# A change to a kernel

A Trainium2 kernel in raw Bass. Each change is traced through the code before it is run; then its result is given, and at the end why.

## The inputs

The reference program's inputs, by name, type and shape:

~~~text
x: float32 [32, 128, 128]
ctx_1024: float32 [32, 128, 128]
mask_Bx1xSxS2_ff0: float32 [32, 1, 128, 128]
mask_Bx1xSxS2_ik1: int32 [32, 1, 128, 128]
L0_xattn_wo_w: float32 [128, 128]
L0_xattn_wo_b: float32 [128]
L0_ffn_Wr: float32 [128, 8]
L0_ffn_br: float32 [8]
L0_ffn_W1: float32 [8, 128, 512]
L0_ffn_b1: float32 [8, 512]
L0_ffn_W2: float32 [8, 512, 128]
L0_ffn_b2: float32 [8, 128]
L1_xattn_wq: float32 [128, 128]
L1_xattn_wk: float32 [128, 128]
L1_xattn_wv: float32 [128, 128]
L1_xattn_wo: float32 [128, 128]
L1_xattn_bq: float32 [128]
L1_xattn_bk: float32 [128]
L1_xattn_bv: float32 [128]
L1_xattn_bo: float32 [128]
L1_ffn_clip_x: float32 [1]
L1_ffn_clip_down: float32 [1]
L1_ffn_w_gate: float32 [352, 128]
L1_ffn_w_up: float32 [352, 128]
L1_ffn_w_down: float32 [128, 352]
L2_xattn_Wq: float32 [128, 128]
L2_xattn_bq: float32 [128]
L2_xattn_Wk: float32 [128, 128]
L2_xattn_bk: float32 [128]
L2_xattn_Wv: float32 [128, 128]
L2_xattn_bv: float32 [128]
L2_xattn_Wo: float32 [128, 128]
L2_xattn_bo: float32 [128]
L2_ffn_slot_init: float32 [64, 128]
L2_ffn_slot_scale: float32 [64, 1]
L2_ffn_w1: float32 [64, 256]
L2_ffn_b1: float32 [64]
L2_ffn_w2: float32 [64, 64]
L2_ffn_b2: float32 [64]
L2_ffn_gru_wih: float32 [384, 128]
L2_ffn_gru_whh: float32 [384, 128]
L2_ffn_gru_bih: float32 [384]
L2_ffn_gru_bhh: float32 [384]
L2_ffn_wv: float32 [128, 128]
L2_ffn_bv: float32 [128]
L2_ffn_wo: float32 [128, 128]
L2_ffn_bo: float32 [128]
L2_ffn_tau: float32 [1]
L3_xattn_Wq: float32 [128, 1024]
L3_xattn_Wkv: float32 [128, 2048]
L3_xattn_Wout: float32 [1024, 128]
L3_xattn_bout: float32 [128]
L3_ffn_sw1: float32 [128, 256]
L3_ffn_sw2: float32 [128, 256]
L3_ffn_sw3: float32 [256, 128]
L3_ffn_ew1: float32 [8, 128, 256]
L3_ffn_ew2: float32 [8, 128, 256]
L3_ffn_ew3: float32 [8, 256, 128]
L3_ffn_rw: float32 [128, 8]
L3_ffn_rb: float32 [8]
~~~

## The kernel

This version passes the check below. Parts that the changes do not touch are left out, as marked.

~~~python
from contextlib import ExitStack
import concourse.bass as bass
import numpy as np
from concourse import mybir
F32 = mybir.dt.float32
BF16 = mybir.dt.bfloat16
F16 = mybir.dt.float16
I32 = mybir.dt.int32
ALU = mybir.AluOpType
ACT = mybir.ActivationFunctionType
AX = mybir.AxisListType.X
RMAX = bass.bass_isa.ReduceOp.max
P = 128
B, S, D = 32, 128, 128
G = 4
NG = B // G
T = G * S
H = 16
DH = D // H
DH3 = 64
IC3 = H * DH3 // P
BLK = 8
NU = G * H // BLK
E0, HID0 = 8, 512
C0 = HID0 // P
E3, HID3 = 8, 256
C3 = HID3 // P
FF1 = 352
CH1 = [(0, 128), (128, 128), (256, 96)]
NC1 = len(CH1)
SLOTS, TOPS, HR = 64, 8, 64
EPS = 1e-5
MAGIC = 1.5 * 2.0 ** 23
QMAX = 127.0
NEG = -1.0e30
W_COLS = [("ident", 128), ("wo0", 128), ("wr0", E0), ("b2_0", 128),
          ("wq1", 128), ("wk1", 128), ("wv1", 128), ("wo1", 128), ("bq1", 1), ("bk1", 1),
          ("wq2", 128), ("wk2", 128), ("wv2", 128), ("wo2p", 512), ("bq2", 1), ("bk2", 1),
          ("w1x", HR), ("w1m", HR), ("w2s", SLOTS), ("b1s", 1), ("wih", 3 * D), ("whh", 3 * D),
          ("wvs", 128), ("wos", 128), ("slot", 128), ("slot_scale", 1), ("rw3", E3),
          ("hm", 4), ("hms", 4), ("below", E0 * E0)]
R_COLS = [("br0", E0), ("wo_b0", D), ("bv1", D), ("bo1", D), ("bv2", D), ("bo2", D), ("b2s", SLOTS),
          ("bih", 3 * D), ("bhh", 3 * D), ("bvs", D), ("bos", D), ("bout3", D), ("rb3", E3),
          ("clip_x", 1), ("clip_down", 1), ("tau", 1)]
def places(cols):
    at, out = 0, {}
    for name, n in cols:
        out[name] = (at, n)
        at += n
    return out, at
W_AT, W_N = places(W_COLS)
R_AT, R_N = places(R_COLS)
NT = 2 * T // P + E0 - 1
NQ = (NT + 3) // 4
PB = 2 * G
NP = NG // 2
NT0 = 2 * PB * S // P + E0 - 1
NQ0 = (NT0 + 3) // 4
NWS = 4
WT0 = 2 * HID0 + C0
TURN = NWS * WT0
TURN_BACK = TURN + NT0 * D
BACK = TURN_BACK + 12 * D
CONST = BACK + 2 * G * D
RANK_CONST = P + 24 + 8
GATE_T = CONST + RANK_CONST
INDEX = GATE_T + T
BIG0 = INDEX + 64 * NP
WT3 = 3 * HID3
NW3 = 4
SHARED = 4 * IC3 * D
SLOTS3 = SHARED + WT3
# ... lines 73 to 77 left out
def build(nc, x_d, ctx_d, ctxT_d, mask0_d, mask1_d, w_d, r_d, rank_d, we0_d, we3_d, big3_d, wg_d, wu_d, wd_d, out_d):
    with ExitStack() as stack:
        def sb(name, shape, dt=F32):
            return stack.enter_context(nc.sbuf_tensor(name, shape, dt))
        def sem(name):
            return stack.enter_context(nc.semaphore(name))
        x_all = sb("x_all", [P, B, D])
        h_all = sb("h_all", [P, NG * NC1, T])
        big = sb("big", [P, max(BIG0, BIG3)])
        w = sb("w", [P, W_N])
        rows = sb("rows", [P, R_N])
# ... lines 89 to 94 left out
        identb = sb("identb", [P, P], BF16)
        ones = sb("ones", [P, P])
        half = sb("half", [P, G])
        sc = sb("sc", [P, 16])
        hmax = sb("hmax", [P, NG * NC1])
        ymax = sb("ymax", [P, NG])
        crz = sb("crz", [P, 2 * D])
        hn_c = sb("hn_c", [P, D])
        hs_c = sb("hs_c", [P, D])
        hsT = sb("hsT", [P, P])
        smean = sb("smean", [P, 1])
        c1 = sb("c1", [P, 1])
        xg = sb("xg", [P, G, D])
        xm = sb("xm", [P, G, D])
        yTm = sb("yTm", [P, T])
        spare = sb("spare", [P, 2, T])
        ctxT = sb("ctxT", [P, T])
        mask1i = sb("mask1i", [P, G, S], I32)
        y = sb("y", [P, G, D])
        yT = sb("yT", [P, T])
        qT = sb("qT", [P, T])
        qm = sb("qm", [P, 4, T])
        kT = sb("kT", [P, T])
        r0 = sb("r0", [P, G, D])
        va = sb("va", [P, G, H, DH + 1])
        pb = sb("pb", [P, 2, BLK * S])
        pt = sb("pt", [P, 2, BLK * S])
        ctx = spare[:, 0, :].rearrange("p (b d) -> p b d", b=G)
        mask0 = spare[:, 1, :].rearrange("p (b k) -> p b k", b=G)
        u3 = spare
        mask1 = mask1i[:, :, :].bitcast(F32)
        ou = sb("ou", [P, 2 * S])
        rc = sb("rc", [P, BLK])
        sums = sb("sums", [P, 2 * BLK])
        rcs = sb("rcs", [P, 2 * BLK])
        nm = sb("nm", [P, 2, BLK])
        o = sb("o", [P, G, D])
        oT = sb("oT", [P, T])
        hT = sb("hT", [P, 8, T])
        lg = sb("lg", [P, G, E0])
        cmp_a = sb("cmp_a", [P, G, E0 * E0])
        cmp_b = sb("cmp_b", [P, G, E0 * E0])
        sel_z = sb("sel_z", [P, PB + 1, E0])
        gates = sb("gates", [P, PB, E0])
        gs = sb("gs", [P, 4 * G])
        ps = stack.enter_context(nc.psum_tensor("ps", [P, 8, 512], F32))
        def W(name, p=P):
            a, n = W_AT[name]
            return w[0:p, a:a + n]
        def R(name):
            a, n = R_AT[name]
            return rows[:, a:a + n]
        def row_bcast(name, n):
            return R(name).unsqueeze(1).to_broadcast([P, n, R_AT[name][1]])
        def tiles(k, n=D):
            return ps[:, k, 0:G * n].rearrange("p (b n) -> p b n", b=G)
        ident = W("ident")
        ws0 = big[:, 0:NWS * WT0].rearrange("p (s n) -> p s n", s=NWS)
        w1_0 = ws0[:, :, 0:HID0].rearrange("p s (c m) -> p s c m", c=C0)
        w2_0 = ws0[:, :, HID0:2 * HID0].rearrange("p s (c m) -> p s c m", c=C0)
        b1_0 = ws0[:, :, 2 * HID0:WT0]
        xs0 = big[:, TURN:TURN_BACK].rearrange("p (t d) -> p t d", t=NT0)
        ys0 = big[:, TURN_BACK:BACK].rearrange("p (q t d) -> p q t d", q=3, t=4)
        yg0 = big[:, BACK:CONST].rearrange("p (k d) -> p k d", k=2 * G)
        gateT = big[0:E0, GATE_T:GATE_T + T]
        xs_d = [nc.dram_tensor(f"sorted_in_{g}", (NT0 * P, D), F32).ap() for g in range(NP)]
        ys_d = [nc.dram_tensor(f"sorted_out_{g}", (NT0 * P, D), F32).ap() for g in range(NP)]
        class Sorting:
            def __init__(self, const, index, batches, tiles):
                self.batches, self.tiles = batches, tiles
                self.fillable = batches * S // P
                self.tri = big[:, const:const + P]
                self.iota = big[0:1, const + P:const + P + tiles]
                self.fills = big[:, const + P + 24:const + P + 24 + self.fillable]
                self.idx = big[:, index:index + 2 * batches].bitcast(I32)
                self.gab = big[:, index + 2 * batches:index + 4 * batches]
                self.tile_e = big[0:1, index + 4 * batches:index + 4 * batches + tiles].bitcast(I32)
# ... lines 172 to 179 left out
        h_d = [nc.dram_tensor(f"hidden_{g}", (P, NC1, T), F32).ap() for g in range(NG)]
# ... lines 181 to 195 left out
        def isem(name):
            s = sem(name)
            counted.append(s)
            return s
# ... lines 200 to 239 left out
        def attention_sems(n, names):
            return {name: isem(f"{name}_{n}") for name in names}
# ... lines 242 to 256 left out
        def linker(v, semaphore):
            count = [0]
            def link(m):
                count[0] += 1
                m.then_inc(semaphore, 1)
                v.wait_ge(semaphore, count[0])
            return link
        def layernorm_stats_dve(v, f, n, x_number):
            if x_number:
                v.wait_ge(f.x_ready, x_number)
            for b in range(G):
                m = v.bn_stats(f.st[:, b, :], f.x[:, b, :])
            m.then_inc(f.ln_stats, 1)
            v.wait_ge(f.ln_stats, n)
            for b in range(G):
                m = v.bn_aggr(f.mv[:, b, :], f.st[:, b, :])
            m.then_inc(f.ln_mean, 1)
            v.wait_ge(f.ln_mean, n)
            v.tensor_scalar(f.ve[:, :], f.mv[:, :, 1], EPS, None, ALU.add).then_inc(f.ln_var, 1)
        def layernorm_pool(g, f, n):
            g.wait_ge(f.ln_var, n)
            g.tensor_tensor(f.rs[:, :], f.ve[:, :], half[:, :], ALU.pow).then_inc(f.ln_rstd, 1)
        def layernorm_apply_dve(v, f, n):
            v.wait_ge(f.ln_rstd, n)
            for b in range(G):
                m = v.tensor_scalar(f.y[:, b, :], f.x[:, b, :], f.mv[:, b, 0:1], f.rs[:, b:b + 1], ALU.subtract,
                                    ALU.mult)
            m.then_inc(f.y_ready, 1)
        def router_pe(pe, wr, bank, rows_T):
            for b in range(G):
                m = pe.matmul(ps[:, bank, b * E0:(b + 1) * E0], rows_T[:, b * S:(b + 1) * S], wr, start=True, stop=True)
            m.then_inc(moe["logits"], 1)
# ... lines 289 to 307 left out
        def router_gates_dve(v, link, sel, gate, n=1):
            v.wait_ge(moe["gate_exp"], n)
            link(v.tensor_tensor(gate, gate, sel, ALU.mult))
            link(v.tensor_reduce(gs[:, G:2 * G], gate, AX, ALU.add))
            link(v.reciprocal(gs[:, 2 * G:3 * G], gs[:, G:2 * G]))
            v.tensor_tensor(gate, gate, gs[:, 2 * G:3 * G].unsqueeze(2).to_broadcast([P, G, E0]),
                            ALU.mult).then_inc(moe["gates"], 1)
            v.wait_ge(moe["gates"], n)
        def router_act(a, gate, n=1):
            a.wait_ge(moe["shifted"], n)
            a.activation(gate, lg[:, :, :], ACT.Exp).then_inc(moe["gate_exp"], 1)
        def sorted_order(tiles):
            order = []
            for t in range(tiles + 2):
                if t < tiles and t % 4 == 0:
                    order.insert(max(0, len(order) - 2), ("turn", t // 4))
                if t < tiles:
                    order.append(("hidden", t))
                if t >= 2:
                    order.append(("output", t - 2))
                    if (t - 2) % 4 == 3 or t - 2 == tiles - 1:
                        order.append(("back", (t - 2) // 4))
            return order
        def quad(q, tiles=NT):
            return 4 * q, min(4 * q + 4, tiles)
        def rank_pe(pe, sort, picked, bank, n_sel):
            n = sort.batches
            pe.wait_ge(moe["sel"], n_sel)
            pe.matmul(ps[:, bank, 0:(n + 1) * E0], sort.tri, picked.rearrange("p b e -> p (b e)"), start=True, stop=False)
            for b in range(n):
                m = pe.matmul(ps[:, bank, (b + 1) * E0:(n + 1) * E0].rearrange("p (b e) -> p b e", e=E0), ones[:, :],
                              picked[:, b:b + 1, :].to_broadcast([P, n - b, E0]), start=False, stop=(b == n - 1))
            m.then_inc(moe["rank"], 1)
# ... lines 341 to 363 left out
        def rank_tiles_dve(v, link, sort):
            nt = sort.tiles
            n_tiles, before, after = (cmp_a[:, 3, i * E0:(i + 1) * E0] for i in range(3))
            n_before = cmp_a[0:1, 3, 40:40 + nt]
            compared = cmp_b[0:1, :, :].rearrange("p a n -> p (a n)")[:, 0:nt * E0].rearrange("p (t e) -> p t e", t=nt)
            link(v.tensor_tensor(after, before, n_tiles, ALU.add))
            link(v.tensor_tensor(compared, sort.iota.unsqueeze(2).to_broadcast([1, nt, E0]),
                                 after[0:1, :].unsqueeze(1).to_broadcast([1, nt, E0]), ALU.is_ge))
            link(v.tensor_reduce(n_before, compared, AX, ALU.add))
            v.tensor_scalar(sort.tile_e, n_before, float(E0 - 1), None, ALU.min).then_inc(moe["tiles"], 1)
        def rank_gates_dve(v, link, sort, gate):
            nb = sort.batches
            pos = cmp_a[:, 2, 0:nb * E0].rearrange("p (b e) -> p b e", b=nb)
            later = cmp_a[:, 3, 24:24 + nb]
            is_later = cmp_a[:, 0, 0:nb * E0].rearrange("p (b e) -> p b e", b=nb)
            part = cmp_a[:, 1, 0:nb * E0].rearrange("p (b e) -> p b e", b=nb)
            rest = cmp_b[:, 3, 0:nb * E0].rearrange("p (b e) -> p b e", b=nb)
            link(v.tensor_tensor(is_later, pos, later.unsqueeze(2).to_broadcast([P, nb, E0]), ALU.is_equal))
            link(v.tensor_tensor(part, gate, is_later, ALU.mult))
            v.tensor_reduce(sort.gab[:, nb:2 * nb], part, AX, ALU.add)
            link(v.tensor_tensor(rest, gate, part, ALU.subtract))
            link(v.tensor_reduce(sort.gab[:, 0:nb], rest, AX, ALU.add))
        ff_parts = [(src, at, m) for src in (wg_d, wu_d) for at, m in CH1] + [(wd_d, 0, P)]
        def ff_raw(t):
            _, _, m = ff_parts[t]
            return h_all[0:m, (19, 20, 22)[t // 3], 0:FF1] if t == 6 else h_all[0:m, (19, 20)[t // 3], t % 3 * P:(t % 3 + 1) * P]
        def ff_rounded(t):
            _, _, m = ff_parts[t]
            return h_all[0:m, 23, t % 2 * 192:(t % 2 + 1) * 192].bitcast(BF16)
# ... lines 393 to 395 left out
            def _(sp):
                sp.dma_start(w[:, :], w_d).then_inc(small_loaded, 16)
                sp.dma_start(rows[:, :], r_d.partition_broadcast(P)).then_inc(small_loaded, 16)
                sp.dma_start(x_all[:, :, :], x_d.rearrange("b s d -> s b d")).then_inc(large_loaded, 16)
                sp.dma_start(big[:, CONST:CONST + RANK_CONST], rank_d).then_inc(large_loaded, 16)
                for t, (src, at, m) in enumerate(ff_parts):
                    sp.dma_start(ff_raw(t), src[at:at + m, :]).then_inc(large_loaded, 16)
                sp.wait_ge(sorted_zero, 1)
                for g in range(NP):
                    sp.dma_start(xs_d[g].rearrange("(t p) d -> p t d", p=P), xs0[:, :, :]).then_inc(xs_zeroed, 16)
                sp.wait_ge(large_loaded, 16 * n_large)
            @block.gpsimd
            def _(g):
                g.memset(ones[:, :], 1.0)
                g.memset(half[:, :], -0.5)
                g.memset(hmax[:, :], 0.0)
                g.memset(va[:, :, :, :], 0.0).then_inc(setup_g, 1)
                g.wait_ge(setup_g, 1)
                g.memset(h_all[:, 13:15, :].rearrange("p a t -> p (a t)")[:, 0:G * H * (DH + 1)]
                         .rearrange("p (n d) -> p n d", d=DH + 1)[:, :, DH:DH + 1], 1.0)
                g.memset(va[:, :, :, DH:DH + 1], 1.0).then_inc(setup_g, 1)
            @block.vector
            def _(v):
                v.memset(sel_z[:, :, :], 0.0)
                v.memset(xs0[:, :, :], 0.0).then_inc(sorted_zero, 1)
                v.memset(gsc[:, :], 0.0)
                v.memset(usc[:, :], 0.0)
                v.wait_ge(small_loaded, 16 * n_small)
                v.tensor_copy(identb[:, :], ident).then_inc(w_rounded, 1)
            @block.scalar
            def _(a):
                a.wait_ge(small_loaded, 16 * n_small)
                a.activation(sc[:, 6:7], R("clip_x"), ACT.Sigmoid)
                a.activation(sc[:, 7:8], R("clip_down"), ACT.Sigmoid)
        first, last = counted[0].num, counted[-1].num
        assert [s.num for s in counted] == list(range(first, last + 1))
        def next_iteration():
            nc.gpsimd.dma_reset(range(moe["scattered"].num, moe["gathered"].num + 1))
            nc.gpsimd.sem_clear(range(first, last + 1))
            nc.all_engine_barrier()
        def mask0_add(v, out, scores, mask):
            return v.tensor_tensor(out, scores, mask.unsqueeze(1).to_broadcast([P, BLK, S]), ALU.add)
        def mask1_clip(v, out, scores, mask):
            return v.scalar_tensor_tensor(out, scores, -100.0, mask.unsqueeze(1).to_broadcast([P, BLK, S]),
                                          ALU.max, ALU.min)
        ORDER = [(layer, g) for layer in range(2) for g in range(NG)]
        NST = len(ORDER)
        NUN = NST * NU
        TILES_AT = [34 + 17 * p for p in range(NP)]
        TILES_LEN = 17
        TILE_PLACES = (0, 1, 2, 2)
        IDLE_A = 3
        def stream(j):
            return ORDER[j] if 0 <= j < NST else (None, None)
        loaded_by, so_far = [], [0, 0]
        for j, (layer, g) in enumerate(ORDER):
            so_far[j % 2] += 48 if layer == 0 else 32
            loaded_by.append(so_far[j % 2])
        order0 = sorted_order(NT0)
        tile_table = {}
        for g in range(NP):
            for k, item in enumerate(order0):
                at, i = TILES_AT[g] + k * TILES_LEN // len(order0), 0
                while (TILE_PLACES[i], at, i) in tile_table:
                    i += 1
                tile_table[(TILE_PLACES[i], at, i)] = (g,) + item
        SLOT_CONST_AT = (14, 22)
        FF_WEIGHT_AT = {25: 6, 30: 0, 33: 1, 38: 2, 41: 3, 46: 4, 49: 5}
        FF_SCALE_AT = 54
        const_order = sorted([*SLOT_CONST_AT, *FF_WEIGHT_AT, FF_SCALE_AT])
        const_copied = att_b["row_psum"]
        def tiles_at(place, n):
            return [tile_table[(place, n, i)] for i in range(len(TILE_PLACES)) if (place, n, i) in tile_table]
        turned0 = {}
        last_evacuated = None
        before0 = {}
        for key in sorted(tile_table, key=lambda key: (key[1], key[2])):
            g, kind, t = tile_table[key]
# ... lines 474 to 487 left out
        keys = [ctxT, kT]
        masks = [mask0, mask1]
        expert_ys = [hT[:, n, :].rearrange("p (b d) -> p b d", b=G) for n in (7, 6, 5)]
        picked0 = [sel_z[:, 0:G, :], sel_z[:, G:PB, :]]
# ... lines 492 to 496 left out
        def x_group(g):
            return x_all[:, bass.ds(g * G, G), :]
        front.y, late.y, last_ln.y = front_y, y, y
        with nc.Block() as block:
            @block.sync
            def _(sp):
                def loads(j):
                    layer, g = stream(j)
                    r = j % 2
                    if j >= 2:
                        sp.wait_ge(s["masked"], NU * (j - 1))
                    if layer == 0:
                        if g:
                            sp.wait_ge(v_pool, g)
                        sp.dma_start(keys[r][:, :], ctxT_d[:, g * T:(g + 1) * T]).then_inc(loaded[r], 16)
                        sp.dma_start(ctx[:, :, :], ctx_rows[:, g * G:(g + 1) * G, :]).then_inc(loaded[r], 16)
                        sp.dma_start(masks[r][:, :, :], mask_rows[0][:, g * G:(g + 1) * G, :]).then_inc(loaded[r], 16)
                    else:
                        if g:
# ... lines 516 to 520 left out
                def load_weights(k):
                    g, t = divmod(k, NT0)
                    if t == 0 or k < NWS:
                        sp.wait_ge(moe["tiles"], g + 1)
                    if k >= NWS:
                        sp.wait_ge(moe["expert"], k - NWS + 1)
                    e = sp.value_load(sort0[g].tile_e[:, t:t + 1], min_val=0, max_val=E0 - 1)
                    sp.dma_start(ws0[:, k % NWS, :], we0_d[bass.ds(e, 1), :, :].rearrange("e p n -> p (e n)"))\
                        .then_inc(weights_loaded[k % NWS], 16)
                def load_sorted(g):
                    sp.wait_ge(moe["scattered"], 16 * 2 * PB * (g + 1))
                    if g:
                        sp.wait_ge(moe["xT_psum"], NQ0 * g)
                    sp.dma_start(xs0[:, :, :], xs_d[g].rearrange("(t p) d -> p t d", p=P))\
                        .then_inc(moe["sorted_loaded"], 16)
                loads(0)
                for n in range(NUN):
# ... lines 538 to 554 left out
                    if n == NUN - 1:
                        sp.wait_ge(s["scores"], NU * (NST - 1))
                        sp.dma_start(keys[0][:, :], ctxT_d[:, 0:T]).then_inc(loaded[0], 16)
                sp.wait_ge(moe["stored"], 16 * NQ0 * NP)
                sp.wait_ge(loaded[0], so_far[0] + 16)
            @block.tensor
            def _(pe):
                aux_read = []
                def aux(reader):
                    if aux_read:
                        pe.wait_ge(*aux_read[-1])
                    aux_read.append(reader)
                def turn_y(f, n, reader):
                    pe.wait_ge(f.y_ready, n)
                    aux(reader)
                    for b in range(G):
                        m = pe.transpose(ps[:, 6, b * P:(b + 1) * P], f.y[:, b, :], ident)
                    m.then_inc(f.yT_psum, 1)
# ... lines 573 to 699 left out
                for n in range(NUN + 2 * NU):
                    if n < NUN:
# ... lines 702 to 711 left out
                        if n:
                            pe.wait_ge(s["masked"], n)
                        for k in range(BLK):
                            i, a = divmod(k, 2)
                            at = 32 * (2 * c + a)
                            m = pe.matmul(ps[:, a, i * S:(i + 1) * S], qms[r][at:at + 32, i, b * S:(b + 1) * S],
                                          keys[r][at:at + 32, b * S:(b + 1) * S], start=True, stop=True)
                        m.then_inc(s["scores"], 1)
                    work(0, n)
                    constants(n)
                    if 0 <= n - 1 < NUN:
                        p = n - 1
                        for k in range(BLK):
                            if k % 4 == 0:
                                if p:
                                    pe.wait_ge(s["p_lo" if k else "p_hi"], p)
                                if not k and not any(tiles_at(place, n) for place in range(3)):
                                    for i in range(IDLE_A):
                                        pe.matmul(ps[:, 2, i % 4 * P:(i % 4 + 1) * P], ident, ident, start=True, stop=True)
                                pe.wait_ge(s["exps"], 2 * p + 1 + k // 4)
                            m = pe.transpose(ps[:, 2 + k // 4, (k % 4) * S:(k % 4 + 1) * S],
                                             pb[:, p % 2, k * S:(k + 1) * S], ident)
# ... lines 734 to 760 left out
            def _(a):
# ... lines 762 to 786 left out
                def work(place, n):
                    j, u = divmod(n, NU)
                    here = (place, u)
                    layer, g = stream(j + 1)
                    if layer == 0 and here == (2, 3):
                        a.wait_ge(front.yT_psum, g + 1)
                        a.wait_ge(s["q_ready"], j + 1)
                        a.activation(qT[:, :], ps[:, 6, :], ACT.Copy).then_inc(front.yT_ready, 1)
                    if layer == 1 and here == (1, 1):
                        a.wait_ge(s["k_psum"], g + 1)
                        a.activation(keys[(j + 1) % 2][:, :], ps[:, 6, :], ACT.Identity, bias=W("bk1"))\
                            .then_inc(s["k_col"], 1)
                    if layer == 1 and here == (1, 5):
                        a.wait_ge(late.yT_psum, g + 1)
                        a.activation(yT[:, :], ps[:, 6, :], ACT.Copy).then_inc(late.yT_ready, 1)
                    if layer == 1 and here == (1, 6):
                        a.wait_ge(s["q_psum"], g + 1)
                        a.wait_ge(s["q_ready"], j + 1)
                        a.activation(qT[:, :], ps[:, 6, :], ACT.Identity, bias=W("bq1")).then_inc(s["q_col"], 1)
                    layer, g = stream(j - 1)
                    if layer is not None and here == (0, 7 if layer else 5):
                        a.wait_ge(s["oT_psum"], j)
                        a.activation(oT[:, :], ps[:, 6, :], ACT.Copy).then_inc(s["oT_ready"], 1)
                    layer, g = stream(j - 2)
                    if layer == 0 and here == (0, 0):
                        a.wait_ge(experts.yT_psum, g + 1)
                        a.activation(yTm[:, :], ps[:, 6, :], ACT.Copy).then_inc(experts.yT_ready, 1)
                    if layer == 0 and here == (0, 1):
                        router_act(a, gates0[g % 2], g + 1)
                    if n == NUN + 2 and place == 1:
                        a.wait_ge(s["k_psum"], NG + 1)
                        a.wait_ge(s["scores"], NUN)
                        a.activation(kT[:, :], ps[:, 6, :], ACT.Identity, bias=W("bk2")).then_inc(s["k_col"], 1)
                    for item in tiles_at(place, n):
                        tile(*item)
                a.wait_ge(front.yT_psum, 1)
                a.activation(qT[:, :], ps[:, 6, :], ACT.Copy).then_inc(front.yT_ready, 1)
                for n in range(NUN + 2 * NU):
# ... lines 825 to 841 left out
                    if n < NUN:
                        a.wait_ge(s["maxed"], n + 1)
                        for k in range(BLK):
                            m = a.activation(pb[:, n % 2, k * S:(k + 1) * S], pb[:, n % 2, k * S:(k + 1) * S], ACT.Exp,
                                             bias=nm[:, n % 2, k:k + 1])
                            if k % 4 == 3:
                                m.then_inc(s["exps"], 1)
                    work(2, n)
            @block.gpsimd
            def _(g_):
                def pow_(f, n):
                    layernorm_pool(g_, f, n)
                def values(j, g):
                    g_.wait_ge(loaded[j % 2], loaded_by[j])
                    if j >= 2:
                        g_.wait_ge(s["pv"], NU * (j - 1))
                    g_.tensor_copy(vas[j % 2][:, :, :, 0:DH].rearrange("p b h d -> p (b h) d"),
                                   ctx[:, :, :].rearrange("p b (h d) -> p (b h) d", h=H)).then_inc(v_pool, 1)
# ... lines 860 to 900 left out
            def _(v):
                link = linker(v, router_steps)
                def stats(f, g, n):
                    f.x = x_group(g)
                    layernorm_stats_dve(v, f, n, 0)
                def apply(f, g, n):
                    f.x = x_group(g)
                    layernorm_apply_dve(v, f, n)
                def queries(j, there, heads_mask):
                    v.wait_ge(*there)
                    if j >= 2:
                        v.wait_ge(s["scores"], NU * (j - 1))
                    for i in range(4):
                        m = v.tensor_scalar(qms[j % 2][:, i, :], qT[:, :], heads_mask[:, i:i + 1], None, ALU.mult)
                    m.then_inc(s["q_ready"], 1)
                def tile(g, kind, t):
                    k = NT0 * g + t
                    if kind == "hidden" and k % 2:
                        v.wait_ge(moe["hid_psum"], k + 1)
                        if k >= 4:
                            v.wait_ge(moe["expert"], k - 3)
                        for c in range(C0):
                            m = v.tensor_scalar(hT[:, k % 4, c * P:(c + 1) * P], ps[:, 5, c * P:(c + 1) * P],
                                                b1_0[:, k % NWS, c:c + 1], 0.0, ALU.add, ALU.max)
                        m.then_inc(moe["hid_dve"], 1)
# ... lines 926 to 940 left out
                def work(place, n):
# ... lines 942 to 956 left out
                    if layer == 1 and here == (1, 3):
                        v.wait_ge(s["v_psum"], g + 1)
                        v.wait_ge(s["pv"], NU * j)
                        v.tensor_tensor(vas[(j + 1) % 2][:, :, :, 0:DH],
                                        ps[:, 6, :].rearrange("p (b h d) -> p b h d", b=G, h=H),
                                        R("bv1").rearrange("p (h d) -> p h d", h=H).unsqueeze(1)
                                        .to_broadcast([P, G, H, DH]), ALU.add).then_inc(v_dve, 1)
                    if layer == 1 and here == (3, 3):
                        combine(g)
# ... lines 966 to 1017 left out
                    if n == NUN + 4 and place == 1:
                        v.wait_ge(s["v_psum"], NG + 1)
                        v.wait_ge(s["pv"], NU * (NST - 1))
                        v.tensor_tensor(va[:, :, :, 0:DH], ps[:, 6, :].rearrange("p (b h d) -> p b h d", b=G, h=H),
                                        R("bv2").rearrange("p (h d) -> p h d", h=H).unsqueeze(1)
                                        .to_broadcast([P, G, H, DH]), ALU.add).then_inc(v_dve, 1)
                    for item in tiles_at(place, n):
                        tile(*item)
# ... lines 1026 to 1028 left out
                def constants_formed(n):
# ... lines 1030 to 1035 left out
                    if n in FF_WEIGHT_AT:
# ... lines 1037 to 1045 left out
                        v.tensor_scalar(ff_rounded(t)[:, 0:FF1 if t == 6 else D], src, QMAX, -QMAX - 1.0,
                                        ALU.min, ALU.max).then_inc(w_rounded, 1)
                def constants_copied(n):
                    if n == SLOT_CONST_AT[0]:
# ... lines 1050 to 1065 left out
                            i = v.tensor_copy((wgq, wuq)[t // 3][:, at:at + m], turned[:, 0:m])
                        else:
                            v.tensor_scalar(h_all[:, 23, 384:512], ident, sc[:, 0:1], None, ALU.mult).then_inc(diag_ready, 1)
                            for c, (at, mc) in enumerate(CH1):
                                i = v.tensor_copy(wdq[0:mc, c, :], turned[0:mc, c * P:(c + 1) * P])
                    if n == FF_SCALE_AT:
                        v.wait_ge(scales_psum, 1)
                        i = v.tensor_copy(dscB[:, :], ps[:, 6, 0:P])
                    if n in const_order:
                        i.then_inc(const_copied, 1)
                queries(0, (front.yT_ready, 1), W("hm"))
                for n in range(NUN + 2 * NU):
                    work(0, n)
                    if 0 <= n - 4 < NUN:
                        p = n - 4
                        j, u = divmod(p, NU)
                        b, c = divmod(u, 2)
                        turned = ps[:, 4, 2 * P:4 * P].rearrange("p (k d) -> p k d", d=32)
                        v.wait_ge(s["o_turned"], p + 1)
                        v.reciprocal(rc[:, :], turned[:, :, DH]).then_inc(s["o_recip"], 1)
                        v.wait_ge(s["o_recip"], p + 1)
                        if u == 0 and j >= 2:
                            v.wait_ge(s["oT_psum"], j - 1)
                        v.tensor_tensor(os_[j % 2][:, b, c * 64:(c + 1) * 64].rearrange("p (k d) -> p k d", d=DH),
                                        turned[:, :, 0:DH], rc[:, :].unsqueeze(2).to_broadcast([P, BLK, DH]), ALU.mult)\
                            .then_inc(s["normed"], 1)
                    if n < NUN:
                        j, u = divmod(n, NU)
                        layer, g = stream(j)
                        b = u // 2
                        if u == 0:
                            v.wait_ge(*((mask_ready, g + 1) if layer else (loaded[j % 2], loaded_by[j])))
                        v.wait_ge(s["scores"], n + 1)
                        if n >= 2:
                            v.wait_ge(s["transposed"], 2 * (n - 1))
                        buf = pb[:, n % 2, :].rearrange("p (j k) -> p j k", k=S)
                        (mask1_clip if layer else mask0_add)(v, buf, ps[:, 0:2, :].rearrange("p a (j k) -> p (a j) k", k=S),
                                                             masks[j % 2][:, b, :]).then_inc(s["masked"], 1)
                        v.wait_ge(s["masked"], n + 1)
                        if n >= 2:
                            v.wait_ge(s["exps"], 2 * (n - 1))
                        v.tensor_reduce(nm[:, n % 2, :], buf, AX, ALU.max, negate=True).then_inc(s["maxed"], 1)
                    work(1, n)
                    if 0 <= n - 1 < NUN and any(tiles_at(place, n) for place in range(3)):
                        p = n - 1
                        v.wait_ge(s["transposed"], 2 * p + 2)
                        if p >= 2:
                            v.wait_ge(s["pv"], p - 1)
                        v.tensor_copy(pt[:, p % 2, 4 * S:8 * S], ps[:, 3, :]).then_inc(s["p_lo"], 1)
                    constants_copied(n)
                    work(2, n)
                    work(3, n)
                    constants_formed(n + 1)
        next_iteration()
        xq = [pt[:, 0, n * 256:(n + 1) * 256].bitcast(BF16) for n in range(2)]
        xqT = [pt[:, 1, n * 256:(n + 1) * 256].bitcast(BF16) for n in range(2)]
        FF_ORDER = list(range(1, NG)) + [0]
        IDLE_B = 3
        spread = hT[:, 7, 0:P]
        with nc.Block() as block:
            @block.sync
            def _(sp):
                sp.dma_start(big[:, 0:SLOTS3], big3_d).then_inc(large_loaded, 16)
                sp.dma_start(big[:, CONST3:INDEX3], rank_d).then_inc(large_loaded, 16)
                for j, g in enumerate(FF_ORDER):
                    if g:
                        sp.wait_ge(moe["hid_dve"], (j + 1) * NC1)
                        sp.dma_start(h_d[g][:, 0:NC1 - 1, :], h_all[:, g * NC1:g * NC1 + NC1 - 1, :]).then_inc(h_stored, 16)
                        sp.dma_start(h_d[g][0:CH1[-1][1], NC1 - 1, :], h_all[0:CH1[-1][1], g * NC1 + NC1 - 1, :])\
                            .then_inc(h_stored, 16)
                sp.wait_ge(large_loaded, 16 * (n_large + 2))
                sp.wait_ge(h_stored, 32 * (NG - 1))
            @block.tensor
            def _(pe):
                t_out = ps[:, 7, 0:256].bitcast(BF16)
                def spread_max(n):
                    pe.wait_ge(max_spread, n)
                    pe.transpose(ps[:, 6, 0:P], spread, ident).then_inc(max_turned, 1)
                def turn(j):
                    pe.wait_ge(front.y_ready, j + 1)
                    if j:
                        pe.wait_ge(front.yT_ready, j)
                    for b in range(G):
                        m = pe.transpose(t_out[:, b * P:(b + 1) * P], xq[j % 2][:, b * D:(b + 1) * D], identb[:, :])
                    m.then_inc(front.yT_psum, 1)
                def idle_work(count):
                    for k in range(count):
                        pe.matmul(ps[:, 7, 256 + k % 2 * P:256 + (k % 2 + 1) * P], ident, ident, start=True, stop=True)
# ... lines 1154 to 1171 left out
                def scaled(j):
                    source = h_all[:, FF_ORDER[j] * NC1, :]
                    a.activation(source, source, ACT.Identity, scale=sc[:, 11:12], bias=sc[:, 12:13]).then_inc(x_copied, 1)
                def rounded(j):
                    a.wait_ge(quantised, j + 1)
                    if j >= 2:
                        a.wait_ge(front.yT_psum, j - 1)
                    a.activation(xq[j % 2], h_all[:, FF_ORDER[j] * NC1, :], ACT.Identity, bias=sc[:, 13:14])\
                        .then_inc(front.y_ready, 1)
                def turned(j):
                    a.wait_ge(front.yT_psum, j + 1)
                    if j >= 2:
                        a.wait_ge(moe["hid_psum"], (j - 1) * NC1)
                    a.activation(xqT[j % 2], ps[:, 7, 0:256].bitcast(BF16), ACT.Copy).then_inc(front.yT_ready, 1)
# ... lines 1186 to 1206 left out
            def _(v):
                link = linker(v, steps)
                def spread_max(n, parts):
                    link(v.tensor_reduce(sc[:, 8:9], parts, AX, ALU.max))
                    v.tensor_scalar(spread, ones[:, :], sc[:, 8:9], None, ALU.mult).then_inc(max_spread, 1)
                    v.wait_ge(max_turned, n)
                    link(v.tensor_reduce(sc[:, 9:10], ps[:, 6, 0:P], AX, ALU.max))
                    link(v.tensor_scalar(sc[:, 10:11], sc[:, 9:10], 1.0 / QMAX, sc[:, 5 + n:6 + n], ALU.mult, ALU.mult))
                    v.reciprocal(sc[:, 11:12], sc[:, 10:11]).then_inc(scales, 1)
                def clipped(j):
                    source = h_all[:, FF_ORDER[j] * NC1, :]
                    v.wait_ge(x_copied, j + 1)
                    v.tensor_scalar(source, source, MAGIC + QMAX, MAGIC - QMAX - 1.0, ALU.min, ALU.max).then_inc(quantised, 1)
                v.memset(sc[:, 12:13], MAGIC)
                v.memset(sc[:, 13:14], -MAGIC)
# ... lines 1222 to 1241 left out
        FILL = 3
        L2_AT = [[NU * g + u if g < FILL else NU * FILL + 2 * NU * (g - FILL) + 2 * u for u in range(NU)] for g in range(NG)]
        L3_AT = [[L2_AT[FILL][0] + 1 + 2 * IC3 * g + 2 * c for c in range(IC3)] for g in range(NG)]
        ROW_AT = [[at[2 * b + 1] + (4 if g == FILL - 1 else 3) for b in range(G)] for g, at in enumerate(L2_AT)]
        SLOT_AT = [10, 22, 41, 57, 73, 89, 105, 121]
        MOE_AT = [at[IC3 - 1] + 4 for at in L3_AT]
        FIRST = -16
# ... lines 1249 to 1252 left out
        TAIL = units[-1][0] + 5
        QK_AT, V_AT, OUT_AT = {}, {}, {}
# ... lines 1255 to 1260 left out
        def find(times, hs):
            for g, at in enumerate(times):
                if at == hs:
                    return g
            return None
        def pro_at(hs, offset):
            return find([at[0] + offset for at in L2_AT], hs)
        def slot_at(hs, offset):
            return find([at + offset for at in SLOT_AT], hs)
        def moe_at(hs, offset):
            return find([at + offset for at in MOE_AT], hs)
        NDW = E3 - NW3
        BANK_T, BANK_PV, BANK_A, BANK_B, BANK_X, BANK_Z = range(2, 8)
        NSH = G
        NTILE = NSH + NT
        WINDOW = 16
        TABLE = [(0, 0, "hidden", 0), (0, 2, "hidden", 1), (1, 1, "hidden", 2), (2, 0, "hidden", 3), (2, 2, "turn", 0),
# ... lines 1278 to 1281 left out
        TAIL_TABLE = [(i // 2, 2 * (i % 2), "hidden", i) for i in range(NTILE)]
        TAIL_TABLE += [((NSH + 4 * q) // 2 - 1, 2, "turn", q) for q in range(NQ)]
        TAIL_WINDOW = 10
        ND = NG - 1
# ... lines 1286 to 1291 left out
        GATHER_AT = [start + len(window[g]) + 2 for g, start in enumerate(tiles_from)]
        LAST = GATHER_AT[-1] + 6
        DENSE_AT = tiles_from[-1] + len(window[-1]) + 1
        COMBINE_AFTER = 6
        DENSE_STEPS = [("hidden", h) for h in range(4)]
        for e in range(E3 + 1):
            DENSE_STEPS += [("output", e)] + [("hidden", h) for h in range(2 * e + 4, min(2 * e + 6, 2 * E3 + 2))]
        def ends_quad(i):
            return i in (NSH - 1, NTILE - 1) or (i >= NSH and (i - NSH) % 4 == 3)
        def quad_of(i):
            return 0 if i < NSH else 1 + (i - NSH) // 4
# ... lines 1303 to 1321 left out
        TAIL_BANKS = [BANK_X, 0, 1, BANK_T]
        x_bank, x_before, z_bank, z_before = {}, {}, {}, {}
        MOE_FROM = tiles_from[0]
        alternating = [n for n, unit in enumerate(units) if unit[0] < MOE_FROM]
        def score_bank(n):
            return BANK_X if n in alternating and n % 2 else 0
        def score_bank_free(n):
            before = [k for k in range(n) if score_bank(k) == score_bank(n)]
            return before[-1] + 1 if before else 0
# ... lines 1331 to 1346 left out
        def tile_items(place, hs):
            return pe_items.get((hs, place), ())
        def evacuations(place, hs):
            return act_items.get((hs, place), ())
        def hidden_rows(place, hs):
            return dve_items.get((hs, place), ())
        def slot512(n, count=1):
            return h_all[:, n:n + count, :].rearrange("p a t -> p (a t)")
        def by_batch(buf):
            return buf.rearrange("p (b d) -> p b d", b=G)
        ctl = ctxT[:, :]
# ... lines 1358 to 1403 left out
        with nc.Block() as block:
# ... lines 1405 to 1473 left out
            def _(pe):
                read_a, read_b = [], []
                def bank_a(reader):
                    if read_a:
                        pe.wait_ge(*read_a[-1])
                    read_a.append(reader)
                def bank_b(reader):
                    if read_b:
                        pe.wait_ge(*read_b[-1])
                    read_b.append(reader)
                def turn_y(f, n):
                    pe.wait_ge(f.y_ready, n)
                    bank_b((f.yT_ready, n))
                    for b in range(G):
                        m = pe.transpose(ps[:, BANK_B, b * P:(b + 1) * P], f.y[:, b, :], ident)
                    m.then_inc(f.yT_psum, 1)
# ... lines 1490 to 1692 left out
                def values(hs):
                    p = unit_at.get(hs - 2)
                    if p is not None:
# ... lines 1696 to 1717 left out
                        m.then_inc(n2["pv"], 1)
                def scores(n):
                    _, layer, g, t = units[n]
                    bank = score_bank(n)
                    if score_bank_free(n):
                        pe.wait_ge(n2["exps"], 2 * score_bank_free(n))
                    if layer == 2:
                        b, c = divmod(t, 2)
# ... lines 1726 to 1734 left out
                    else:
                        pe.wait_ge(n2["q_col"], IC3 * g + t + 1)
                        pe.wait_ge(n2["k3_col"], IC3 * g + t + 1)
                        for b in range(G):
                            for a in range(2):
                                m = pe.matmul(ps[:, bank + a, b * S:(b + 1) * S],
                                              q3[t % 2][64 * a:64 * a + 64, b * S:(b + 1) * S],
                                              k3[t % 2][64 * a:64 * a + 64, b * S:(b + 1) * S], start=True, stop=True)
                    m.then_inc(n2["scores"], 1)
                def dense(kind, i):
                    if kind == "hidden":
# ... lines 1746 to 1802 left out
            def _(a):
# ... lines 1804 to 1828 left out
                def copy_yT(f, n, out):
                    a.wait_ge(f.yT_psum, n)
                    a.activation(out, ps[:, BANK_B, :], ACT.Copy).then_inc(f.yT_ready, 1)
                def work(place, hs):
# ... lines 1833 to 1842 left out
                    if chunk and place == 1:
# ... lines 1844 to 1846 left out
                        if before is not None:
                            a.wait_ge(n2["scores"], before + 1)
                        a.activation(q3[c % 2], ps[:, BANK_A, :], ACT.Copy, scale=DH3 ** -0.5).then_inc(n2["q_col"], 1)
                    chunk = V_AT.get(hs)
# ... lines 1851 to 1868 left out
                    if g and place == 2:
                        a.wait_ge(n2["k_psum"], g)
                        if g >= 2:
                            a.wait_ge(n2["scores"], number[(2, g - 2, NU - 1)] + 1)
                        a.activation(keys[g % 2], ps[:, BANK_B, :], ACT.Identity, bias=W("bk2")).then_inc(n2["k_col"], 1)
                    g = slot_at(hs, 1)
# ... lines 1875 to 1879 left out
                    if g is not None and place == 2:
                        a.wait_ge(slot["shifted"], g + 1)
                        a.activation(slg, slg, ACT.Exp).then_inc(slot["exps"], 1)
                    g = slot_at(hs, 4)
                    if g is not None and place == 2:
# ... lines 1885 to 1921 left out
                for hs in range(FIRST, LAST + 1):
                    n, p = unit_at.get(hs), unit_at.get(hs - 1)
                    for half in range(2):
                        if n is not None:
                            if half == 0:
                                a.wait_ge(n2["maxed"], n + 1)
                                if n >= 2:
                                    a.wait_ge(n2["transposed"], 2 * (n - 1))
                            for k in range(4):
                                e = 4 * half + k
                                m = a.activation(pb[:, n % 2, e * S:(e + 1) * S], ps[:, score_bank(n) + half, k * S:(k + 1) * S], ACT.Exp,
                                                 bias=nm[:, n % 2, e:e + 1], accum_out=sums[:, 8 * (n % 2) + e:8 * (n % 2) + e + 1])
                            m.then_inc(n2["exps"], 1)
                        if half == 0:
                            if p is not None:
# ... lines 1937 to 1966 left out
            def _(g_):
                def pow_(f, n):
                    layernorm_pool(g_, f, n)
                def add_bias(f, g, bias):
                    g_.wait_ge(f.y_ready, g + 1)
                    g_.tensor_tensor(x_group(g), x_group(g), row_bcast(bias, G), ALU.add).then_inc(n2["bias_" + bias], 1)
                def norm(n, half):
                    g_.wait_ge(n2["sums_turned"], 2 * n + half + 1)
                    p4 = pb[:, n % 2, 4 * half * S:4 * (half + 1) * S].rearrange("p (k s) -> p k s", k=4)
                    r4 = rcs[:, 8 * (n % 2) + 4 * half:8 * (n % 2) + 4 * half + 4]
                    g_.tensor_tensor(p4, p4, r4.unsqueeze(2).to_broadcast([P, 4, S]), ALU.mult).then_inc(n2["p_normed"], 1)
                for hs in range(FIRST, LAST + 1):
                    n, p = unit_at.get(hs), unit_at.get(hs - 1)
# ... lines 1980 to 2031 left out
            def _(v):
# ... lines 2033 to 2035 left out
                def stats(f, g):
                    f.x = x_group(g)
                    layernorm_stats_dve(v, f, g + 1, 0)
                def apply(f, g):
                    f.x = x_group(g)
                    layernorm_apply_dve(v, f, g + 1)
# ... lines 2042 to 2087 left out
                def work(place, hs):
# ... lines 2089 to 2091 left out
                    if chunk and place == 2:
# ... lines 2093 to 2095 left out
                        if before is not None:
                            v.wait_ge(n2["scores"], before + 1)
                        v.tensor_copy(k3[c % 2], ps[:, BANK_A, :]).then_inc(n2["k3_col"], 1)
                    chunk = OUT_AT.get(hs)
# ... lines 2100 to 2112 left out
                    for b in range(G):
# ... lines 2114 to 2121 left out
                        if g is not None and place == 1:
                            v.wait_ge(n2["q2_col"], g + 1)
                            if g:
                                v.wait_ge(n2["scores"], number[(2, g - 1, 2 * b + 1)] + 1)
                            for i in range(4):
                                m = v.tensor_scalar(qm[:, i, b * S:(b + 1) * S], qT[:, b * S:(b + 1) * S],
# ... lines 2128 to 2148 left out
                    if g and place == 1:
# ... lines 2150 to 2152 left out
                        v.tensor_tensor(vas[g % 2][:, :, :, 0:DH],
                                        ps[:, BANK_B, :].rearrange("p (b h d) -> p b h d", b=G, h=H),
                                        R("bv2").rearrange("p (h d) -> p h d", h=H).unsqueeze(1)
                                        .to_broadcast([P, G, H, DH]), ALU.add).then_inc(v_dve, 1)
                    g = slot_at(hs, 0)
                    if g is not None and place == 1:
# ... lines 2159 to 2187 left out
                    if g is not None and place == 1:
                        v.wait_ge(slot["exps"], g + 1)
                        slink(v.tensor_tensor(alpha, slg, srep, ALU.mult))
                        slink(v.tensor_reduce(srow[:, 0:G], alpha, AX, ALU.add))
# ... lines 2192 to 2286 left out
                def hs_rows():
                    return hs_c[:, :].unsqueeze(1).to_broadcast(both)
                def maxima(n):
                    v.wait_ge(n2["scores"], n + 1)
                    if n >= 2:
                        v.wait_ge(n2["exps"], 2 * (n - 1))
                    bank = score_bank(n)
                    v.tensor_reduce(nm[:, n % 2, :], ps[:, bank:bank + 2, :].rearrange("p a (j k) -> p (a j) k", k=S), AX,
                                    ALU.max, negate=True).then_inc(n2["maxed"], 1)
                def sums_inv(n, half):
                    at = 8 * (n % 2) + 4 * half
                    v.wait_ge(n2["exps"], 2 * n + half + 1)
                    if n >= 2:
                        v.wait_ge(n2["p_normed"], 2 * (n - 2) + half + 1)
                    v.reciprocal(rcs[:, at:at + 4], sums[:, at:at + 4]).then_inc(n2["sums_turned"], 1)
# ... lines 2302 to 2326 left out
            def _(sp):
                sp.wait_ge(out_stored, 16 * NG)
def pack(parts, names, height):
    return np.concatenate([np.asarray(parts[name], np.float32).reshape(height, -1) for name, _ in names], axis=1)
def kernel(**inputs):
# ... lines 2332 to 2334 left out
    def col(v):
        return v.reshape(-1, 1)
    def pad(v):
        return np.concatenate([v, np.zeros((P - v.shape[0], v.shape[1]), v.dtype)], axis=0)
    def head_rows(v):
        out = np.zeros((P, 4, D), np.float32)
        for block in range(4):
            for k in range(4):
                at = (4 * block + k) * DH
                out[32 * k:32 * k + DH, block, :] = v[at:at + DH, :]
        return out.reshape(P, 4 * D)
    h_of = np.arange(P) // DH % 4
    head = (h_of[:, None] == np.arange(4)[None, :]).astype(np.float32)
    below = np.tile((np.arange(E0)[None, :] < np.arange(E0)[:, None]).astype(np.float32).reshape(1, -1), (P, 1))
    parts = {
# ... lines 2350 to 2358 left out
        "slot": np.tile(a["L2_ffn_slot_init"], (2, 1)), "slot_scale": np.tile(a["L2_ffn_slot_scale"], (2, 1)),
# ... lines 2360 to 2369 left out
    def down(v, chunks):
        return v.reshape(v.shape[0], chunks, P, v.shape[2]).transpose(2, 0, 1, 3).reshape(P, -1)
    inner = IC3 * P
    steps = np.concatenate([np.arange(24), P * np.arange(8)]).astype(np.float32)
    arrays = {
# ... lines 2375 to 2377 left out
        "rank": np.concatenate([np.triu(np.ones((P, P), np.float32), 1), np.tile(steps, (P, 1))], axis=1),
# ... lines 2379 to 2389 left out
    args = [nc.dram_tensor(f"in_{k}", v.shape, mybir.dt.from_np(v.dtype), kind="ExternalInput").ap()
            for k, v in arrays.items()]
    out = nc.dram_tensor("out", (B, S, D), F32, kind="ExternalOutput").ap()
# ... lines 2393 to 2396 left out
~~~

## The check

Each version is built for the chip and then run in the instruction-level simulator with its race detector on. The run must end, and the outputs must be finite and agree with the reference within bounds. A version can fail by a data race, a semaphore race, a deadlock, NaN or inf, wrong values, a read of memory that it has not written, or a refusal by the build. The simulator fills memory that was never written with NaN and refuses most reads of bytes that still belong to an earlier tile. The race detector takes semaphore waits and drains, with what follows from them, as order. Queue order serves between TensorE's matmuls and transposes, except in the row-tile case below; on another engine it does not order a compute instruction's write after an earlier compute instruction's read, whatever the distance. It also counts as data races, when nothing orders them, two engines on one PSUM bank and 32-partition quadrant, reads included; two matmuls from different row tiles of one tiling mode into one bank and quadrant; and two Pool instructions in which different Q7 cores both read or both write the same 16 partitions, the cores being counted from each operand's start partition. A wait on an engine's compute instruction covers its earlier compute instructions. Most reads of SBUF or PSUM bytes last written under another tensor's name are refused, padding included.

## Change 1, to the kernel above

~~~diff
--- before.py
+++ after.py
@@ -1099,12 +1099,24 @@
                         if n >= 2:
                             v.wait_ge(s["transposed"], 2 * (n - 1))
                         buf = pb[:, n % 2, :].rearrange("p (j k) -> p j k", k=S)
-                        (mask1_clip if layer else mask0_add)(v, buf, ps[:, 0:2, :].rearrange("p a (j k) -> p (a j) k", k=S),
+                        if layer == 0:
+                            if n >= 2:
+                                v.wait_ge(s["exps"], 2 * (n - 1))
+                            for k in range(BLK):
+                                a, i = divmod(k, 4)
+                                m = v.tensor_tensor_reduce(buf[:, k, :], ps[:, a, i * S:(i + 1) * S], masks[j % 2][:, b, :], -1.0,
+                                                           -NEG, ALU.add, ALU.max, nm[:, n % 2, k:k + 1])
+                            m.then_inc(s["masked"], 1)
+                            v.wait_ge(s["masked"], n + 1)
+                            v.tensor_copy(nm[:, n % 2, :], nm[:, n % 2, :]).then_inc(s["maxed"], 1)
+                        else:
+                          (mask1_clip if layer else mask0_add)(v, buf, ps[:, 0:2, :].rearrange("p a (j k) -> p (a j) k", k=S),
                                                              masks[j % 2][:, b, :]).then_inc(s["masked"], 1)
-                        v.wait_ge(s["masked"], n + 1)
-                        if n >= 2:
+                        if layer:
+                          v.wait_ge(s["masked"], n + 1)
+                          if n >= 2:
                             v.wait_ge(s["exps"], 2 * (n - 1))
-                        v.tensor_reduce(nm[:, n % 2, :], buf, AX, ALU.max, negate=True).then_inc(s["maxed"], 1)
+                          v.tensor_reduce(nm[:, n % 2, :], buf, AX, ALU.max, negate=True).then_inc(s["maxed"], 1)
                     work(1, n)
                     if 0 <= n - 1 < NUN and any(tiles_at(place, n) for place in range(3)):
                         p = n - 1
~~~

### Trace

1. Hunk in the vector block, scores part of unit `n`. The single `mask0_add` over `ps[:, 0:2, :]` (banks 0 and 1) is replaced for layer 0 by eight `tensor_tensor_reduce` calls. Each reads `ps[:, a, i * S:(i + 1) * S]` and `masks[j % 2][:, b, :]`, and writes `buf[:, k, :]` and `nm[:, n % 2, k:k + 1]`. Their immediates are `-1.0` and `-NEG`, their ops `ALU.add` and `ALU.max`.
   - The `exps` wait moves ahead of them in layer 0. `masked` is raised once, by the eighth call.
   - An in-place `tensor_copy` of `nm` raises `maxed` in place of the negated `tensor_reduce`.

2. Python structure. The body under `if layer:` is at one indent throughout, with the `exps` wait nested deeper under `if n >= 2:`, so it parses. The `else:` body is one expression. `a, i = divmod(k, 4)` rebinds names local to the vector function, where the engine is `v`. `m` is set on every trip. Nothing is harmed.

3. Indices. PE writes score k with `i, a = divmod(k, 2)` to `ps[:, a, i * S:...]`. The old read flattened `(a j)`, so output place k came from bank k // 4, columns (k % 4) * 128. The new `divmod(k, 4)` gives k=0 -> (0, 0), k=3 -> (0, 3), k=4 -> (1, 0), k=7 -> (1, 3). That is the same mapping. Shapes are [128, 128] for both inputs and the output, and [128, 1] for the accumulator. One input is in PSUM and one in SBUF, within the limit of one PSUM tensor that the Trainium skill's PSUM page sets for VectorE. The outputs are in SBUF.

4. Could the calls overwrite a buffer still in use?
   - n = 0: neither `transposed` nor `exps` is awaited, and both `pb` slots are fresh. `mask0` and the scores are covered by `loaded[0]` and `s["scores"] >= 1`.
   - n = 2, slot 0: `v.wait_ge(s["transposed"], 2)` covers PE's transposes of unit 0. `v.wait_ge(s["exps"], 2)` covers both halves of ScalarE's reads of `nm` and `pb` for unit 0.
   - n = 5, slot 1: transposed >= 8 and exps >= 8 cover units 0 to 3, and unit 3 was the last user of slot 1.
   - With `NU` = 8 and `NG` = 8, layer 0 ends at n = 63: transposed >= 124 and exps >= 124 cover unit 61.

   The accumulators are written earlier than `nm` used to be, and the `transposed` and `exps` waits before them cover the earlier reads of `nm`.

5. Does the moved wait make a cycle? For n, `exps` 2(n - 1) belongs to unit n - 2. Directly before those Exps ScalarE waits for `maxed` n - 1, which an earlier trip of the vector loop raised. The printed dependency points backwards, so this wait closes no cycle. ScalarE's work items are partly left out, but the same count was already awaited a few instructions later.

6. Same-engine read after write on `nm`. The DRAIN does not order a VectorE read after write. Here the eighth call increments `masked` and `v.wait_ge(s["masked"], n + 1)` precedes the copy. A wait on a compute instruction covers the engine's earlier compute instructions, so all eight accumulators are ordered. The copy reads and writes the same eight elements at equal positions. ScalarE waits `maxed` >= n + 1 before reading. At n = 64 the count is continuous, one `masked` and one `maxed` per unit. PE's `v`-side gate for the next scores, `pe.wait_ge(s["masked"], n)`, is met only after the last PSUM read. Bank order and counts hold.

7. What values reach `nm` and `buf`? The old code put s + mask in `buf` and, by `negate=True`, -max(s + mask) in `nm`. ScalarE then computes `Exp(pb + nm)`, at most 1. The new call carries -1.0 and -NEG. `NEG` is -1.0e30, so the second number is +1.0e30. The Trainium skill does not say how this instruction applies its two numbers, so each plausible reading is tried.

8. Reading one: out = (in0 op0 in1) * scale, and the accumulator is a fold of out by op1 seeded with the scalar. For a sample row with s + mask = {2, -1}, out = {-2, 1}. The fold is max(1e30, -2, 1) = 1e30. So `nm` = 1e30, and `buf` holds negated scores. A negated maximum would need `ALU.min` with that seed, and even then `buf` would have the wrong sign for the Exp.

9. Reading two: out is left unscaled and the scale acts on the folded result. The fold is max(1e30, 2, -1) = 1e30, and `nm` = -1e30. Only a reading in which -1.0 also turns the seed into -1e30 and leaves `buf` unscaled gives -2, the right value. That needs the scale to act on the seed and the result but not the elements.

10. Follow reading one at unit 0, k = 0. ScalarE runs `Exp` of x' = pb + 1e30, about 1e30, which is far above fp32 overflow for exp, so every element is +inf. PE transposes `pb` against `ident`: inf * 0 is NaN under a plain product, and otherwise inf enters the PV product. `rc` is the reciprocal of the denominator, inf, which gives 0, and inf * 0 is NaN.
    Under reading two, Exp of about -1e30 is 0 in every element, the denominator column is 0, its reciprocal is inf and 0 * inf is NaN. Both readings lose finiteness in the first unit.

11. Does anything later repair it? The inserted `v.tensor_copy(nm[:, n % 2, :], nm[:, n % 2, :])` changes no value and applies no sign. `mask0_add` is no longer used for layer 0. The normalising `tensor_tensor` multiplies `turned` by `rc` without a clamp. The attention output feeds the rest of the model, so the damage is not confined.

12. Weighing. Ordering, counts, banks and indices close by the lines in steps 3 to 6, so races and deadlock are unlikely. The seed +1e30 under `ALU.max` swamps the row maximum in every lane of every layer-0 unit, on every schedule. The exponential then gives inf, or zero sums whose reciprocals are inf. A refusal of the instruction by the build stays possible, as does the unusual reading of the immediates in step 9. The forecast is inf or NaN at the first layer-0 softmax.

Verdict before the run: it produces NaN or inf (chance of passing: 7 in 100).

### Result

The version produced NaN or inf.

~~~text
NonfiniteError: dt.float32@pb_set:[[2048, 128], [1, 128]]_acted has 16384 nonfinite elements, 100%
~~~

## Trying a fix

Steps 8 and 10, reading one, found this fault: the 16384 nonfinite elements of `pb_set` are one whole 128 by 128 `Exp` output. The repair is to keep `buf` unscaled, seed the maximum with `NEG`, and negate `nm` once before `maxed`, which suits either reading.

~~~diff
--- before.py
+++ after.py
@@ -1105,9 +1105,9 @@
                             for k in range(BLK):
                                 a, i = divmod(k, 4)
-                                m = v.tensor_tensor_reduce(buf[:, k, :], ps[:, a, i * S:(i + 1) * S], masks[j % 2][:, b, :], -1.0,
-                                                           -NEG, ALU.add, ALU.max, nm[:, n % 2, k:k + 1])
+                                m = v.tensor_tensor_reduce(buf[:, k, :], ps[:, a, i * S:(i + 1) * S], masks[j % 2][:, b, :], 1.0,
+                                                           NEG, ALU.add, ALU.max, nm[:, n % 2, k:k + 1])
                             m.then_inc(s["masked"], 1)
                             v.wait_ge(s["masked"], n + 1)
-                            v.tensor_copy(nm[:, n % 2, :], nm[:, n % 2, :]).then_inc(s["maxed"], 1)
+                            v.tensor_scalar(nm[:, n % 2, :], nm[:, n % 2, :], -1.0, None, ALU.mult).then_inc(s["maxed"], 1)
                         else:
                           (mask1_clip if layer else mask0_add)(v, buf, ps[:, 0:2, :].rearrange("p a (j k) -> p (a j) k", k=S),
~~~

With scale 1.0 and seed `NEG`, `buf` holds score plus mask and `nm` its row maximum; the in-place multiply then gives the negative bias that `Exp` needs. The `masked` wait stands between the eight accumulator writes and that multiply, and `maxed` still counts once per unit. The remaining risk is an accumulator convention that differs from both readings, or a race that the nonfinite stop hid. Counts and bank order are unchanged, so passing is likely. Chance of passing: 86 in 100.

The patched version passed the check.

The pass confirms scale 1.0, seed `NEG` and one negation together; it does not separate the three, and the patched version was not run on a chip. The patch cures the fault and keeps the fused add and maximum in layer 0. It adds no wait and gives up nothing of the change. The `exps` wait still stands before the folds, as the change placed it. No other printed place has the slip.

## Why change 1 failed

The rule that decides is arithmetic in the code: a fold by `ALU.max` needs a seed that does not exceed the maximum of its data, and the bias of `ACT.Exp`, here the negated row maximum, must keep the exponentials finite and their row sum above zero. Before the change, `mask0_add` left the sums unscaled, and `tensor_reduce` with `negate=True` took no seed and flipped the sign itself. A chip computing the same fold would overflow likewise (not run).

The trace in hindsight. The forecast was right. Steps 8 and 10 decided it, and they hold for reading one. Step 7 left the use of the two immediates open. The result narrows that doubt: step 9's reading two, with `nm` = -1e30, would give finite zeros from Exp, so the message rules it out, as it does the harmless reading. The failure stands at the activation output, before the transpose and reciprocal that step 10 also followed. The build's acceptance of the instruction, left open in step 12, is settled too. Neither the message nor the pass of the patched version shows whether -1.0 had also scaled the elements of `buf`, since the patched version passes 1.0.

To carry over. When an add and a max reduction are fused into one instruction with scale and seed immediates, work out the fold with the actual seed: for `ALU.max` it must not lie above the maximum of the data, and the sign flip that `negate=True` gave must be done explicitly.
